# Software-pipeline reorder across the gpsimd, scalar, vector and tensor engines: bias and logit PSUM banks changed, expert-bias matmul and expert-sum folds moved between steps, layernorm root moved one step earlier

A Trainium2 kernel in raw Bass, reviewed for correctness before it was run.

## The reference

~~~python
import numpy as np
import jax
import jax.numpy as jnp
def _softmax(x, axis=-1):
    return jax.nn.softmax(x, axis=axis)
def _gelu(x):
    return jax.nn.gelu(x, approximate=True)
def _silu(x):
    return jax.nn.silu(x)
def _sigmoid(x):
    return jax.nn.sigmoid(x)
def _layernorm(x, axis=-1, eps=1e-05):
    m = jnp.mean(x, axis=axis, keepdims=True)
    v = jnp.var(x, axis=axis, keepdims=True)
    return (x - m) / jnp.sqrt(v + eps)
def _scatter_add(tgt, idx, src, axis=0):
    return tgt.at[idx].add(src)
def _segment_sum(src, seg, n):
    return jax.ops.segment_sum(src, seg, n)
kernel_name = 'mk_adaln_d1_jaxref_r8_0735a8'
def setup_inputs(seed: int=0):
    np.random.seed(seed)
    _w = jnp.asarray
    def _L0_attn_setup():
        import jax, jax.numpy as jnp
        import numpy as np
        B, T, D = (4, 512, 128)
        def _ssm(v, A, C):
            decay = jax.nn.sigmoid(A)
            vT = jnp.swapaxes(v, 0, 1)
            def step(h, vt):
                h = decay * h + vt
                return (h, h)
            h0 = jnp.zeros(vT.shape[1:], dtype=v.dtype)
            _, hs = jax.lax.scan(step, h0, vT)
            return jnp.swapaxes(hs, 0, 1) * C
        key = jax.random.key(seed)
        ks = jax.random.split(key, 7)
        s_in = 1.0 / np.sqrt(D)
        return {'x': jax.random.normal(ks[0], (B, T, D), dtype=jnp.float32), 'W_in': jax.random.uniform(ks[1], (D, 2 * D), jnp.float32, -s_in, s_in), 'b_in': jax.random.uniform(ks[2], (2 * D,), jnp.float32, -s_in, s_in), 'A': jax.random.normal(ks[3], (D,), dtype=jnp.float32), 'C': jax.random.normal(ks[4], (D,), dtype=jnp.float32), 'W_out': jax.random.uniform(ks[5], (D, D), jnp.float32, -s_in, s_in), 'b_out': jax.random.uniform(ks[6], (D,), jnp.float32, -s_in, s_in)}
    _L0_attn_in = _L0_attn_setup()
    def _L0_ffn_setup():
        import jax, jax.numpy as jnp
        import numpy as np
        THRESHOLD = 0.1
        key = jax.random.key(seed)
        k1, k2, k3 = jax.random.split(key, 3)
        B, S, D, E = (4, 512, 128, 8)
        inputs = jax.random.normal(k1, (B, S, D), dtype=jnp.float32)
        gate_w = jax.random.normal(k2, (D, E), dtype=jnp.float32) * 0.02
        gate_b = jnp.zeros((E,), dtype=jnp.float32)
        expert_w = jax.random.normal(k3, (E, D, D), dtype=jnp.float32) * 0.02
        expert_b = jnp.zeros((E, D), dtype=jnp.float32)
        return {'inputs': inputs, 'gate_w': gate_w, 'gate_b': gate_b, 'expert_w': expert_w, 'expert_b': expert_b}
    _L0_ffn_in = _L0_ffn_setup()
    _L0_c = _w((lambda *s: np.random.randn(*s).astype(np.float32) * 0.05)(8, 128))
    _L0_wmod = _w((lambda *s: np.random.randn(*s).astype(np.float32) * 0.05)(128, 6 * 128) * 128 ** (-0.5))
    _d = {'L0_attn_x': _L0_attn_in['x'], 'L0_attn_W_in': _L0_attn_in['W_in'], 'L0_attn_b_in': _L0_attn_in['b_in'], 'L0_attn_A': _L0_attn_in['A'], 'L0_attn_C': _L0_attn_in['C'], 'L0_attn_W_out': _L0_attn_in['W_out'], 'L0_attn_b_out': _L0_attn_in['b_out'], 'L0_ffn_gate_w': _L0_ffn_in['gate_w'], 'L0_ffn_gate_b': _L0_ffn_in['gate_b'], 'L0_ffn_expert_w': _L0_ffn_in['expert_w'], 'L0_ffn_expert_b': _L0_ffn_in['expert_b'], 'L0_c': _L0_c, 'L0_wmod': _L0_wmod}
    _x0 = _d['L0_attn_x']
    _d['L0_attn_x'] = jax.random.normal(jax.random.fold_in(jax.random.key(seed), 1), (8, 1024, 128), dtype=_x0.dtype)
    del _x0
    return _d
def reference(L0_attn_x, L0_attn_W_in, L0_attn_b_in, L0_attn_A, L0_attn_C, L0_attn_W_out, L0_attn_b_out, L0_ffn_gate_w, L0_ffn_gate_b, L0_ffn_expert_w, L0_ffn_expert_b, L0_c, L0_wmod):
    def _L0_attn_ref(x, W_in, b_in, A, C, W_out, b_out):
        import jax, jax.numpy as jnp
        import numpy as np
        B, T, D = (4, 512, 128)
        def _ssm(v, A, C):
            decay = jax.nn.sigmoid(A)
            vT = jnp.swapaxes(v, 0, 1)
            def step(h, vt):
                h = decay * h + vt
                return (h, h)
            h0 = jnp.zeros(vT.shape[1:], dtype=v.dtype)
            _, hs = jax.lax.scan(step, h0, vT)
            return jnp.swapaxes(hs, 0, 1) * C
        proj = x @ W_in + b_in
        v, gate = jnp.split(proj, 2, axis=-1)
        gate = jax.nn.sigmoid(gate)
        y = gate * _ssm(v, A, C)
        return y @ W_out + b_out
    def _L0_ffn_ref(inputs, gate_w, gate_b, expert_w, expert_b):
        import jax, jax.numpy as jnp
        import numpy as np
        THRESHOLD = 0.1
        d = inputs.shape[-1]
        x = inputs.reshape(-1, d)
        gate_logits = jax.nn.softmax(x @ gate_w + gate_b, axis=-1)
        selected = (gate_logits >= THRESHOLD).astype(x.dtype)
        weights = gate_logits * selected
        wsum = jnp.sum(weights, axis=-1, keepdims=True)
        weights = weights / jnp.where(wsum == 0, jnp.ones_like(wsum), wsum)
        E = expert_w.shape[0]
        out = jnp.zeros((x.shape[0], expert_w.shape[-1]), dtype=x.dtype)
        for e in range(E):
            out = out + weights[:, e:e + 1] * (x @ expert_w[e] + expert_b[e])
        return out.reshape(*inputs.shape[:-1], out.shape[-1])
    x = L0_attn_x
    mod = (_silu(L0_c) @ L0_wmod).reshape(L0_c.shape[0], 6, 1, -1)
    sa, ca, ga, sb, cb, gb = (mod[:, 0], mod[:, 1], mod[:, 2], mod[:, 3], mod[:, 4], mod[:, 5])
    ga = (2 * (ga >= 0) - 1) * jnp.maximum(jnp.abs(ga), 0.25)
    gb = (2 * (gb >= 0) - 1) * jnp.maximum(jnp.abs(gb), 0.25)
    h = _layernorm(x, axis=-1) * (1 + ca) + sa
    x = x + ga * _L0_attn_ref(h, L0_attn_W_in, L0_attn_b_in, L0_attn_A, L0_attn_C, L0_attn_W_out, L0_attn_b_out)
    h = _layernorm(x, axis=-1) * (1 + cb) + sb
    x = x + gb * _L0_ffn_ref(h, L0_ffn_gate_w, L0_ffn_gate_b, L0_ffn_expert_w, L0_ffn_expert_b)
    return x
_drawn_inputs = setup_inputs
def setup_inputs(seed=0):
    import zlib
    import numpy as np
    out = dict(_drawn_inputs(seed))
    spreads = {'L0_ffn_gate_b': (0.0, 0.8), 'L0_ffn_expert_b': (0.0, 0.777)}
    factors = {'L0_attn_b_in': 3.692, 'L0_attn_b_out': 4.289, 'L0_ffn_gate_w': 4.616}
    for name, (base, spread) in spreads.items():
        noise = np.random.default_rng([zlib.crc32(name.encode()), seed]).standard_normal(out[name].shape)
        drawn = base * np.exp(spread * noise) if base else spread * noise
        out[name] = jnp.asarray(drawn.astype(out[name].dtype))
    for name, factor in factors.items():
        out[name] = (out[name] * factor).astype(out[name].dtype)
    return out
~~~

## The kernel before

This version passed the check below.

Parts that the change does not touch are left out, as marked.

~~~python
from contextlib import ExitStack
import concourse.bass as bass
from concourse import mybir
F32 = mybir.dt.float32
F32R = mybir.dt.float32r
BF16 = mybir.dt.bfloat16
I32 = mybir.dt.int32
ALU = mybir.AluOpType
ACT = mybir.ActivationFunctionType
AX = mybir.AxisListType
P = 128
TILES = 4
GROUP = TILES * P
LN_EPS = 1e-5
THRESHOLD = 0.1
GATE_FLOOR = 0.25
RSQRT_SEED = float(0x5F3759DF)
SLOTS = 4
RING = 4
HALVES = 8
DVE_HALF = 7
PART = 32
def adaln_kernel(nc, x_d, w_in_d, b_in_d, a_d, c_skip_d, w_out_d, b_out_d, gate_w_d, gate_b_d,
# ... lines 24 to 29 left out
    TE = TILES * experts
# ... lines 31 to 33 left out
    with ExitStack() as ctx:
        def sb(name, shape, dt=F32):
            return ctx.enter_context(nc.sbuf_tensor(name, shape, dt))
        def bank(name):
            return ctx.enter_context(nc.psum_tensor(name, [P, 512], F32))
        def sem(name):
            return ctx.enter_context(nc.semaphore(name))
# ... lines 41 to 184 left out
        block = ctx.enter_context(nc.Block())
        def steps(eng, step, first, last):
            for s in range(first, first_looped):
                step(s, 0)
# ... lines 189 to 193 left out
        def wait_apart(eng, *waits):
            waits = [(semaphore, v if isinstance(v, int) else eng.to_reg(v)) for semaphore, v in waits]
            eng.wait_ge(ident_ready, 1)
            for semaphore, value in waits:
                eng.wait_ge(semaphore, value)
        def tile(buf, slot, j):
            return buf[:, slot, j * P:(j + 1) * P]
        def by_tile(ap):
            return ap.rearrange("p (j n) -> p j n", j=TILES)
        def slot_of(buf, g):
# ... lines 204 to 207 left out
        def _(sp):
# ... lines 209 to 211 left out
            def load(g):
                sp.dma_start(slot_of(x_in, g), x_g[g]).then_inc(x_loaded, 16)
            def refill(g):
                arrived(g + SLOTS - 1)
                wait_apart(sp, (x1_ready, g + 1))
                sp.dma_start(slot_of(x_in, g), x_g[g + SLOTS]).then_inc(x_loaded, 16)
            def store(g):
                wait_apart(sp, (out_ready, g + 1))
                sp.dma_start(out_g[g], slot_of(x1, g)).then_inc(out_sent, 16)
                sp.wait_ge(out_sent, 16 * (g + 1))
                sp.sem_inc(x1_free, 1)
# ... lines 223 to 238 left out
            with sp.Fori(groups - SLOTS - head, groups) as g:
                store(g)
            sp.wait_ge(out_sent, 16 * groups)
        @block.gpsimd
        def _(pool):
            nc.gpsimd.memset(ident[:, :], 0.0).then_inc(ident_zero, 1)
            nc.gpsimd.memset(expert_b[:, :], 0.0).then_inc(zeroed, 1)
            pool.wait_ge(ident_zero, 1)
            nc.gpsimd.affine_select(out=ident[:, :], in_=ident[:, :], compare_op=ALU.not_equal,
                                    fill=1.0, base=0, pattern=[[-1, P]],
                                    channel_multiplier=1).then_inc(ident_ready, 1)
# ... lines 250 to 252 left out
            nc.gpsimd.memset(pick_bf[:, :, :], 0.0).then_inc(zeroed, 1)
            def norm(src, slot_src, dst, pair, col):
                for j in range(TILES):
                    last = nc.gpsimd.tensor_scalar(
                        tile(dst, pair % 2, j), tile(src, slot_src, j),
                        neg_mean[:, pair % 2, col + j:col + j + 1],
                        rstd[:, pair % 2, col + j:col + j + 1], ALU.add, ALU.mult)
                return last
            def fold(g, t, q):
                for k in (2 * t, 2 * t + 1):
                    pool.wait_ge(e_used[k % RING], 2 * g + k // RING + 1 + 2 * q)
                nc.gpsimd.tensor_tensor(z[:, g % 2, t, 0:4, :], z[:, g % 2, t, 0:4, :],
                                        z[:, g % 2, t, 4:8, :], ALU.add).then_inc(pair_added, 1)
            def step(s, i):
                q = SLOTS * i
                g1, g0, gt = s + 1, s, s - 1
                E, T = 0 <= g0 < groups, 0 <= gt < groups
                if T:
                    fold(gt, 2, q)
                if g1 >= 2:
                    if g1 < groups:
                        wait_apart(pool, (rstd_ready, g1 + 3 + q), (x1t_ready, g1 - 1 + q))
                else:
                    pool.wait_ge(rstd_ready, g1 + 3)
                if 0 <= g1 < groups:
                    norm(x1, g1 % SLOTS, xn2, g1, 0).then_inc(xn2_ready, 1)
                if E:
                    fold(g0, 0, q)
                if T:
                    wait_apart(pool, (mix_ready, gt + 1 + q))
                    if gt == 0:
                        pool.wait_ge(gb_ready, 1)
                    b = gt // per_batch + (SLOTS // per_batch) * i
                    nc.gpsimd.tensor_tensor(
                        mix_g[:, gt % 2], mix[:, gt % 2],
                        gb_all[:, bass.ds(b, 1), :].to_broadcast([P, TILES, P]),
                        ALU.mult).then_inc(mixg_ready, 1)
                if 0 <= g1 + 2 < groups:
                    if g1 >= 0:
                        wait_apart(pool, (xt_ready, g1 + 1 + q))
                    norm(x_in, (g1 + 2) % SLOTS, xn1, g1, TILES).then_inc(xn1_ready, 1)
                if E:
                    fold(g0, 1, q)
                    pool.wait_ge(pair_added, 4 * g0 + 2 + 4 * q)
                    nc.gpsimd.tensor_tensor(z[:, g0 % 2, 0:2, 0:2, :], z[:, g0 % 2, 0:2, 0:2, :],
                                            z[:, g0 % 2, 0:2, 2:4, :], ALU.add).then_inc(pair_added, 1)
                if s == -3:
                    pool.wait_ge(hi_ready, 1)
                    nc.gpsimd.tensor_tensor(expert_w_lo[:, :], expert_w[:, :],
                                            expert_w_hi[:, :].bitcast(F32),
                                            ALU.subtract).then_inc(lo_ready, 1)
            steps(pool, step, -3, groups)
        @block.scalar
        def _(act):
            def column(v):
                return v.rearrange("(p o) -> p o", o=1)
            def row(v):
                return v.rearrange("(o n) -> o n", o=1)
            act.dma_start(a_col[:, :], column(a_d)).then_inc(early_in, 16)
            act.dma_start(b_gate[:, :], column(b_in_d[P:2 * P])).then_inc(early_in, 16)
            act.dma_start(c_col[:, :], column(c_skip_d)).then_inc(early_in, 16)
            act.dma_start(b_v_row[:, :], row(b_in_d[0:P])).then_inc(early_in, 16)
            act.dma_start(b_out_row[:, :], row(b_out_d).to_broadcast([batches, P])).then_inc(early_in, 16)
            act.dma_start(w_out[:, :], w_out_d).then_inc(late_in, 16)
            act.dma_start(gate_w[:, :], gate_w_d).then_inc(late_in, 16)
            act.dma_start(gate_b[:, :], row(gate_b_d).to_broadcast([P, experts])).then_inc(late_in, 16)
            for h in range(2):
                act.dma_start(
                    expert_w[:, h * 512:(h + 1) * 512].rearrange("p (e n) -> p e n", e=4),
                    expert_w_d[4 * h:4 * h + 4].rearrange("e d n -> d e n")).then_inc(late_in, 16)
            act.wait_ge(cond_in, 32)
            act.wait_ge(early_in, 16 * 6)
            nc.scalar.activation(cond_tanh[:, :], cond[:, :], ACT.Tanh, scale=0.5)
            nc.scalar.activation(a_tanh[:, :], a_col[:, :], ACT.Tanh, scale=0.5)
            nc.scalar.mul(b_gate_half[:, :], b_gate[:, :], 0.5)
            nc.scalar.mul(c_half[:, :], c_col[:, :], 0.5).then_inc(tanh_ready, 1)
            act.wait_ge(silu_t_done, 1)
            nc.scalar.mul(silu_t[:, :], bank_a[:, 0:batches], 0.5).then_inc(silu_ready, 1)
            act.wait_ge(zeroed, 1)
            for part in range(3):
                for t in range(TILES):
                    r = part * TE + t * experts
                    act.dma_start(expert_b[r:r + experts, t * P:(t + 1) * P], expert_b_d).then_inc(bias_in, 16)
            def late_prep():
                act.wait_ge(late_in, 16 * 5)
                nc.scalar.copy(expert_w_hi[:, :], expert_w[:, :]).then_inc(hi_ready, 1)
                act.wait_ge(bias_in, 16 * 3 * TILES)
                nc.scalar.copy(expert_b_parts[:, :], expert_b[:, :]).then_inc(hi_ready, 1)
                act.wait_ge(gb_done, 1)
                for h in range(2):
                    last = nc.scalar.copy(gb_all[:, 4 * h:4 * h + 4, :],
                                          ring[2 + h][:, :].rearrange("p (b n) -> p b n", b=4))
                last.then_inc(gb_ready, 1)
            def mod(k, b):
                return mod_cols[:, k, bass.ds(b, 1)]
            def weigh(g0, k, q):
                r, t, h = k % RING, k // 2, k % 2
                act.wait_ge(e_ready[r], 2 * g0 + k // RING + 1 + 2 * q)
                for e in range(4 * h, 4 * h + 4):
                    last = nc.scalar.activation(
                        z[:, g0 % 2, t, e, :], ring[r][:, (e % 4) * P:(e % 4 + 1) * P], ACT.Copy,
                        scale=wts[:, g0 % 2, t, e:e + 1])
                last.then_inc(e_used[r], 1)
            def step(s, i):
                q = SLOTS * i
                g2, g1, g0 = s + 2, s + 1, s
                bq = (SLOTS // per_batch) * i
                A, B, E = 0 <= g2 < groups, 0 <= g1 < groups, 0 <= g0 < groups
                if A:
                    if g2 == 0:
                        act.wait_ge(mod_ready, 1)
                    if g2 >= 2:
                        wait_apart(act, (xt_ready, g2 + 1 + q), (g_ready, g2 - 1 + q))
                    else:
                        act.wait_ge(xt_ready, g2 + 1)
                    b = g2 // per_batch + bq
                    nc.scalar.activation(h1_t[:, g2 % 2, :], bank_a[:, :], ACT.Identity,
                                         bias=mod(0, b), scale=mod(1, b)).then_inc(h1_ready, 1)
                if s == -2:
                    late_prep()
                if E:
                    act.wait_ge(wt_ready, g0 + 1 + q)
                    nc.scalar.copy(w_parts_t[:, g0 % 2, :], bank_g[0:3 * TE, 0:P]).then_inc(wt_copied, 1)
                    act.wait_ge(w_ready, g0 + 1 + q)
                    weigh(g0, 0, q)
                    weigh(g0, 1, q)
                if A:
                    act.wait_ge(g_ready, g2 + 1 + q)
                    if g2 >= 2:
                        act.wait_ge(y_ready, g2 - 1 + q)
                    nc.scalar.activation(gate_th[:, g2 % 2, :], bank_g[:, :], ACT.Tanh,
                                         bias=b_gate_half[:, 0:1], scale=0.5).then_inc(gate_done, 1)
                if E:
                    weigh(g0, 2, q)
                if B:
                    if g1 >= 2:
                        wait_apart(act, (x1t_ready, g1 + 1 + q), (h2_split, g1 - 1 + q),
                                   (e_ready[RING - 1], 2 * g1 - 2 + 2 * q))
                    else:
                        act.wait_ge(x1t_ready, g1 + 1)
                    b = g1 // per_batch + bq
                    nc.scalar.activation(h2_t[:, g1 % 2, :], bank_b[:, :], ACT.Identity,
                                         bias=mod(2, b), scale=mod(3, b))
                    nc.scalar.activation(h2_hi[:, g1 % 2, :], bank_b[:, :], ACT.Identity,
                                         bias=mod(2, b), scale=mod(3, b)).then_inc(h2_ready, 1)
                if E:
                    weigh(g0, 3, q)
                    weigh(g0, 4, q)
                if B:
                    act.wait_ge(sub_ready, g1 + 1 + q)
                    nc.scalar.activation(l_exp[:, :, :], l_sub[:, :, :], ACT.Exp).then_inc(exp_ready, 1)
                if E:
                    for k in range(5, DVE_HALF):
                        weigh(g0, k, q)
            steps(act, step, -2, groups - 1)
        @block.vector
        def _(dve):
            vec = nc.vector
            made = [0]
            def prep(ins):
# ... lines 413 to 415 left out
            def split_rows(src, rest, mid, dst, n):
                prep(vec.tensor_copy(dst[0:n, :], src))
                prep(vec.tensor_tensor(rest, src, dst[0:n, :], ALU.subtract))
                prep(vec.tensor_copy(dst[PART:PART + n, :], rest))
                prep(vec.tensor_copy(mid, dst[PART:PART + n, :]))
                prep(vec.tensor_tensor(rest, rest, mid, ALU.subtract))
                return vec.tensor_copy(dst[2 * PART:2 * PART + n, :], rest)
            def picks():
                one_hot = ident[0:batches, 0:batches].unsqueeze(2).to_broadcast([batches, batches, P])
                dve.wait_ge(ident_ready, 1)
                vec.tensor_copy(pick[:, :, :], one_hot)
                dve.wait_ge(zeroed, 2)
                for part in range(3):
                    last = vec.tensor_copy(pick_bf[PART * part:PART * part + batches, :, :], one_hot)
                last.then_inc(picks_ready, 1)
            def modulation():
                dve.wait_ge(mod_done, 1)
                for k, plus in ((0, 0.0), (1, 1.0), (2, 0.0), (3, 1.0)):
                    last = vec.tensor_scalar(mod_cols[:, k, :], bank_b[:, k * batches:(k + 1) * batches],
                                             plus, None, ALU.add)
                last.then_inc(mod_ready, 1)
                dve.wait_ge(mod_done, 2)
                rows = bank_v[0:batches, 0:2 * P]
# ... lines 439 to 458 left out
            def bias_parts():
                dve.wait_ge(hi_ready, 2)
                low = slice(2 * TE, 3 * TE)
                vec.tensor_tensor(expert_b_parts[low, :], expert_b[low, :],
                                  expert_b_parts[low, :].bitcast(F32), ALU.subtract) \
                    .then_inc(bias_parts_ready, 1)
            def stats(buf, g, bn, j):
                return vec.bn_stats(bn[:, j, :], tile(buf, g % SLOTS, j))
            ROOT = 11
            def root(n, pair, q):
                par = pair % 2
                if n:
                    dve.wait_ge(root_step, ROOT * (pair + 2) + n + ROOT * q)
                else:
                    dve.wait_ge(stats_done, pair + 3 + q)
# ... lines 474 to 476 left out
                elif n == 1:
                    ins = vec.tensor_scalar(half_bits[:, :], var_e[:, :].bitcast(I32), 1, None,
                                            ALU.logical_shift_right)
                elif n == 2:
                    ins = vec.tensor_scalar(guess[:, :].bitcast(I32), half_bits[:, :], -1.0, RSQRT_SEED,
                                            ALU.mult, ALU.add)
                elif n % 3 == 0:
                    ins = vec.scalar_tensor_tensor(out=guess_t[:, :], in0=guess[:, :], scalar=-0.5,
                                                   in1=guess[:, :], op0=ALU.mult, op1=ALU.mult)
                elif n % 3 == 1:
                    ins = vec.tensor_tensor(guess_t[:, :], guess_t[:, :], var_e[:, :], ALU.mult)
                else:
                    dst = rstd[:, par, :] if n == ROOT else guess[:, :]
                    ins = vec.scalar_tensor_tensor(out=dst, in0=guess_t[:, :], scalar=1.5,
                                                   in1=guess[:, :], op0=ALU.add, op1=ALU.mult)
                ins.then_inc(rstd_ready if n == ROOT else root_step, 1)
            ROUTER = 7
            def router(n, g, q):
                def before(k):
                    dve.wait_ge(router_step, ROUTER * g + k + ROUTER * q)
                spread = [P, TILES, experts]
                if n == 0:
                    dve.wait_ge(logit_ready, g + 1 + q)
                    vec.tensor_tensor(logit[:, :, :],
                                      bank_v[:, 0:TE].rearrange("p (j e) -> p j e", j=TILES),
                                      gate_b[:, :].unsqueeze(1).to_broadcast(spread),
                                      ALU.add).then_inc(logit_read, 1)
                elif n == 1:
                    dve.wait_ge(logit_read, g + 1 + q)
                    vec.tensor_reduce(l_max[:, :], logit[:, :, :], AX.X, ALU.max).then_inc(router_step, 1)
                elif n == 2:
                    before(1)
                    vec.tensor_tensor(l_sub[:, :, :], logit[:, :, :],
                                      l_max[:, :].unsqueeze(2).to_broadcast(spread),
                                      ALU.subtract).then_inc(sub_ready, 1)
                elif n == 3:
                    dve.wait_ge(exp_ready, g + 1 + q)
                    vec.tensor_reduce(l_sum[:, :], l_exp[:, :, :], AX.X, ALU.add).then_inc(router_step, 1)
                elif n == 4:
                    before(2)
                    vec.scalar_tensor_tensor(out=keep[:, :, :], in0=l_sum[:, :].unsqueeze(2).to_broadcast(spread),
                                             scalar=THRESHOLD, in1=l_exp[:, :, :],
                                             op0=ALU.mult, op1=ALU.is_le).then_inc(router_step, 1)
                elif n == 5:
                    before(3)
                    vec.tensor_tensor(w_kept[:, :, :], keep[:, :, :], l_exp[:, :, :],
                                      ALU.mult).then_inc(router_step, 1)
                elif n == 6:
                    before(4)
                    vec.tensor_reduce(w_sum[:, :], w_kept[:, :, :], AX.X, ALU.add).then_inc(router_step, 1)
                elif n == 7:
                    before(5)
# ... lines 529 to 536 left out
                elif n == 9:
                    dve.wait_ge(w_ready, g + 1 + q)
                    if g >= 1:
                        dve.wait_ge(wt_ready, g + q)
                    vec.tensor_copy(w_parts[:, 0:3:2, :],
                                    wts[:, g % 2].rearrange("p j e -> p (j e)").unsqueeze(1)
                                    .to_broadcast([P, 2, TE])).then_inc(router_step, 1)
                else:
                    before(7)
                    vec.tensor_tensor(w_parts[:, 1, :], wts[:, g % 2].rearrange("p j e -> p (j e)"),
                                      w_parts[:, 0, :].bitcast(F32), ALU.subtract).then_inc(wp_ready, 1)
            def chain(n, g, q):
                if n == 0:
                    dve.wait_ge(e_ready[3], 2 * g + 2 + 2 * q)
                    dve.wait_ge(e_used[2], 2 * g + 2 + 2 * q)
                else:
                    dve.wait_ge(chain_step, 3 * g + n + 3 * q)
                ins = vec.scalar_tensor_tensor(
                    out=z[:, g % 2, 3, 0, :], in0=ring[3][:, n * P:(n + 1) * P],
                    scalar=wts[:, g % 2, 3, 4 + n:5 + n], in1=z[:, g % 2, 3, 0, :],
                    op0=ALU.mult, op1=ALU.add)
                ins.then_inc(e_used[3] if n == 3 else chain_step, 1)
            def step(s, i):
                q = SLOTS * i
                g2, g1, gt = s + 2, s + 1, s - 1
                A, B, T = 0 <= g2 < groups, 0 <= g1 < groups, 0 <= gt < groups
                next_norm = 0 <= g2 + 2 < groups
                for n in range(ROOT + 1):
                    if B or 0 <= g1 + 2 < groups:
                        root(n, g1, q)
                    if T and 2 <= n < 6:
                        chain(n - 2, gt, q)
                    if T and n == 7:
                        dve.wait_ge(pair_added, 4 * gt + 3 + 4 * q)
                        vec.tensor_tensor(mix[:, gt % 2, 0:2, :], z[:, gt % 2, 0:2, 0, :],
                                          z[:, gt % 2, 0:2, 1, :], ALU.add)
                if T:
                    dve.wait_ge(pair_added, 4 * gt + 4 + 4 * q)
                    dve.wait_ge(e_used[3], 2 * gt + 2 + 2 * q)
                    vec.tensor_reduce(mix[:, gt % 2, 2:4, :],
                                      z[:, gt % 2, 2:4, 0:4, :].rearrange("p t e n -> p t n e"),
                                      AX.X, ALU.add).then_inc(mix_step, 1)
                    dve.wait_ge(bias_ready, gt + 1 + q)
                    dve.wait_ge(mix_step, gt + 1 + q)
                    vec.tensor_tensor(mix[:, gt % 2], mix[:, gt % 2], by_tile(bank_b[:, :]),
                                      ALU.add).then_inc(mix_ready, 1)
                if A:
                    if g2 == 0:
                        v_bias()
                    dve.wait_ge(v_ready, g2 + 1 + q)
                    if g2 % per_batch:
                        dve.wait_ge(scan_done, g2 + q)
                    vec.tensor_tensor_scan(
                        hs[:, g2 % 2, :], decay[:, 0:1].to_broadcast([P, GROUP]), bank_v[:, :],
                        hs[:, (g2 - 1) % 2, GROUP - 1:GROUP] if g2 % per_batch else 0.0,
                        ALU.mult, ALU.add).then_inc(scan_done, 1)
                    dve.wait_ge(scan_done, g2 + 1 + q)
                    dve.wait_ge(gate_done, g2 + 1 + q)
                    vec.scalar_tensor_tensor(out=y_t[:, g2 % 2, :], in0=gate_th[:, g2 % 2, :], scalar=1.0,
                                             in1=hs[:, g2 % 2, :], op0=ALU.add,
                                             op1=ALU.mult).then_inc(y_ready, 1)
                if g2 == 0:
                    out_weights()
                if g1 == 0:
                    bias_parts()
                if T:
                    dve.wait_ge(mixg_ready, gt + 1 + q)
                    vec.tensor_tensor(x1[:, gt % SLOTS, :],
                                      mix_g[:, gt % 2].rearrange("p j n -> p (j n)"),
                                      x1[:, gt % SLOTS, :], ALU.add).then_inc(out_ready, 1)
                if B:
                    dve.wait_ge(h2_ready, g1 + 1 + q)
                    vec.tensor_tensor(h2_lo[:, g1 % 2, :], h2_t[:, g1 % 2, :],
                                      h2_hi[:, g1 % 2, :].bitcast(F32),
                                      ALU.subtract).then_inc(h2_split, 1)
                if A:
                    dve.wait_ge(o_ready, g2 + 1 + q)
                    dve.wait_ge(x1_free, g2 + 1 + q)
                    vec.tensor_tensor(x1[:, g2 % SLOTS, :], bank_a[:, :], x_in[:, g2 % SLOTS, :],
                                      ALU.add).then_inc(x1_ready, 1)
                if next_norm:
                    dve.wait_ge(x_ready, g2 + 3 + q)
                todo = [(x_in, g2 + 2, bn1, j) for j in range(TILES) if next_norm]
                todo += [(x1, g2, bn2, j) for j in range(TILES) if A]
                for n in range(9):
                    if B:
                        router(n, g1, q)
                    for _ in range(3 if n == 2 else 1):
                        if todo:
                            if A and len(todo) == TILES:
                                dve.wait_ge(x1_ready, g2 + 1 + q)
                            last = stats(*todo.pop(0))
                if A or next_norm:
                    last.then_inc(bn_done, 1)
                if B:
                    router(9, g1, q)
                    router(10, g1, q)
                if A or next_norm:
                    wait_apart(dve, (bn_done, g2 + 3 + q))
                    for j in range(TILES):
                        if A:
                            last = vec.bn_aggr(mean_var[:, j, :], bn2[:, j, :])
                        if next_norm:
                            last = vec.bn_aggr(mean_var[:, TILES + j, :], bn1[:, j, :])
                    last.then_inc(stats_done, 1)
            vec.memset(mean_var[:, :, :], 1.0)
            picks()
            dve.wait_ge(tanh_ready, 1)
            vec.scalar_tensor_tensor(out=cond_silu2[:, :], in0=cond_tanh[:, :], scalar=1.0,
                                     in1=cond[:, :], op0=ALU.add, op1=ALU.mult).then_inc(silu2_ready, 1)
            step(-4, 0)
            modulation()
            steps(dve, step, -3, groups)
        @block.tensor
        def _(pe):
            mm = nc.tensor.matmul
            pe.wait_ge(ident_ready, 1)
            pe.wait_ge(silu2_ready, 1)
            nc.tensor.transpose(bank_a[:, 0:batches], cond_silu2[:, :],
                                ident[0:batches, 0:batches]).then_inc(silu_t_done, 1)
            pe.wait_ge(silu_ready, 1)
            pe.wait_ge(cond_in, 32)
            for k, section in enumerate((0, 1, 3, 4)):
                last = mm(bank_b[:, k * batches:(k + 1) * batches],
                          wmod[:, section * P:(section + 1) * P], silu_t[:, :], start=True, stop=True)
            last.then_inc(mod_done, 1)
            for k, section in enumerate((2, 5)):
                last = mm(bank_v[0:batches, k * P:(k + 1) * P], silu_t[:, :],
                          wmod[:, section * P:(section + 1) * P], start=True, stop=True)
            last.then_inc(mod_done, 1)
            def gate_rows():
                pe.wait_ge(picks_ready, 1)
                pe.wait_ge(guarded, 1)
                for k, done in ((0, ga_done), (1, gb_done)):
                    for b in range(batches):
                        last = mm(ring[2 * k + b // 4][:, (b % 4) * P:(b % 4 + 1) * P], pick[:, b, :],
                                  g_rows[:, k * P:(k + 1) * P], start=True, stop=True)
                    last.then_inc(done, 1)
            def turn(bank_x, src, par, done):
                for j in range(TILES):
                    last = nc.tensor.transpose(bank_x[:, j * P:(j + 1) * P], tile(src, par, j), ident[:, :])
                last.then_inc(done, 1)
            def half(k, g0, q):
                r, t, h = k % RING, k // 2, k % 2
                if g0 >= 1 or k >= RING:
                    pe.wait_ge(e_used[r], 2 * g0 + k // RING + 2 * q)
                cols = slice(4 * h * P, (4 * h + 4) * P)
                hi, lo = tile(h2_hi, g0 % 2, t), tile(h2_lo, g0 % 2, t)
                mm(ring[r][:, :], hi, expert_w_hi[:, cols], start=True, stop=False)
                mm(ring[r][:, :], hi, expert_w_lo[:, cols], start=False, stop=False)
                mm(ring[r][:, :], lo, expert_w_hi[:, cols], start=False, stop=True).then_inc(e_ready[r], 1)
            def step(s, i):
                q = SLOTS * i
                g2, g1, g0 = s + 2, s + 1, s
                bq = (SLOTS // per_batch) * i
                A, B, E = 0 <= g2 < groups, 0 <= g1 < groups, 0 <= g0 < groups
                if A:
                    pe.wait_ge(xn1_ready, g2 + 1 + q)
                    if g2 >= 1:
                        pe.wait_ge(x1_ready, g2 + q)
                    turn(bank_a, xn1, g2 % 2, xt_ready)
                if s == -2:
                    gate_rows()
                if s == 0:
                    pe.wait_ge(lo_ready, 1)
                    pe.wait_ge(outw_ready, 1)
                    pe.wait_ge(gb_ready, 1)
                if E:
                    pe.wait_ge(h2_split, g0 + 1 + q)
                    half(0, g0, q)
                    pe.wait_ge(wp_ready, g0 + 1 + q)
                    pe.wait_ge(gate_done, min(g2, groups) + q)
                    nc.tensor.transpose(bank_g[0:3 * TE, 0:P],
                                        w_parts[:, :, :].bitcast(F32).rearrange("p a b -> p (a b)"),
                                        ident[:, :]).then_inc(wt_ready, 1)
                    half(1, g0, q)
                if A:
                    pe.wait_ge(h1_ready, g2 + 1 + q)
                    if g2 == 0:
                        pe.wait_ge(early_in, 16 * 6)
                        pe.wait_ge(v_bias_ready, 1)
                    if g0 >= 0:
                        pe.wait_ge(logit_read, g0 + 1 + q)
                    mm(bank_v[:, :], b_v_parts[:, :], ones_bf[:, :], start=True, stop=False)
                    mm(bank_v[:, :], w_in[:, 0:P], h1_t[:, g2 % 2, :], start=False,
                       stop=True).then_inc(v_ready, 1)
                    if g0 >= 0:
                        pe.wait_ge(wt_copied, g0 + 1 + q)
                    mm(bank_g[:, :], w_in[:, P:2 * P], h1_t[:, g2 % 2, :], start=True,
                       stop=True).then_inc(g_ready, 1)
                if E:
                    half(2, g0, q)
                    half(3, g0, q)
                if B:
                    pe.wait_ge(xn2_ready, g1 + 1 + q)
                    if g0 >= 1:
                        pe.wait_ge(mix_ready, g0 + q)
                    turn(bank_b, xn2, g1 % 2, x1t_ready)
                if A:
                    pe.wait_ge(y_ready, g2 + 1 + q)
                    if g2 == 0:
                        pe.wait_ge(outw_ready, 1)
                    b = g2 // per_batch + bq
                    mm(bank_a[:, :], pick_bf[:, bass.ds(b, 1), :].rearrange("p b n -> p (b n)"),
                       gab_parts[:, :].unsqueeze(1).to_broadcast([3 * PART, TILES, P]),
                       start=True, stop=False)
                    for j in range(TILES):
                        last = mm(bank_a[:, j * P:(j + 1) * P], tile(y_t, g2 % 2, j),
                                  w_outg[:, bass.ds(b, 1), :].rearrange("p b n -> p (b n)"),
                                  start=False, stop=(j == TILES - 1))
                    last.then_inc(o_ready, 1)
                if E:
                    half(4, g0, q)
                if B:
                    pe.wait_ge(h2_ready, g1 + 1 + q)
                    if A:
                        pe.wait_ge(scan_done, g2 + 1 + q)
                    else:
                        pe.wait_ge(logit_read, g1)
                    for j in range(TILES):
                        last = mm(bank_v[:, j * experts:(j + 1) * experts], tile(h2_t, g1 % 2, j),
                                  gate_w[:, :], start=True, stop=True)
                    last.then_inc(logit_ready, 1)
                if E:
                    half(5, g0, q)
                    pe.wait_ge(wt_copied, g0 + 1 + q)
                    if s == 0:
                        pe.wait_ge(bias_parts_ready, 1)
                    if not B:
                        pe.wait_ge(mix_ready, g0)
                    mm(bank_b[:, :], w_parts_t[:, g0 % 2, :], expert_b_parts[:, :], start=True,
                       stop=True).then_inc(bias_ready, 1)
                    half(6, g0, q)
                    half(7, g0, q)
            steps(pe, step, -2, groups - 1)
_INS = ["L0_attn_x", "L0_attn_W_in", "L0_attn_b_in", "L0_attn_A", "L0_attn_C", "L0_attn_W_out",
        "L0_attn_b_out", "L0_ffn_gate_w", "L0_ffn_gate_b", "L0_ffn_expert_w", "L0_ffn_expert_b",
        "L0_c", "L0_wmod"]
_OUTS = [((8, 1024, 128), "float32")]
def kernel(**inputs):
    import numpy as _np
# ... lines 778 to 782 left out
    for name in _INS:
        a = _np.ascontiguousarray(inputs[name])
        arrays[f"in_{name}_dram"] = a
        args.append(nc.dram_tensor(f"in_{name}_dram", a.shape, _mybir.dt.from_np(a.dtype), kind="ExternalInput").ap())
    for i, (shape, dtype) in enumerate(_OUTS):
        dt = _mybir.dt.from_np(_np.dtype(dtype))
        args.append(nc.dram_tensor(f"out_{i}_dram", shape, dt, kind="ExternalOutput").ap())
# ... lines 790 to 793 left out
~~~

## The change

The rewrite shortens the critical path of each pipeline step. The reciprocal root for a pair now runs at the end of the vector step that gathered its statistics, interleaved with the router, so both norms can start first thing in the next gpsimd step. Gate logits move from `bank_v` to `bank_b`. The expert-bias matmul moves to `bank_a`, one step later, which extends the tensor engine by one step. Scalar and tensor work is re-sequenced so that h2, the gate and the weighted expert copies arrive in the order their consumers need.

~~~diff
--- before.py
+++ after.py
@@ -266,19 +266,19 @@
             def step(s, i):
                 q = SLOTS * i
                 g1, g0, gt = s + 1, s, s - 1
                 E, T = 0 <= g0 < groups, 0 <= gt < groups
-                if T:
-                    fold(gt, 2, q)
                 if g1 >= 2:
                     if g1 < groups:
                         wait_apart(pool, (rstd_ready, g1 + 3 + q), (x1t_ready, g1 - 1 + q))
                 else:
                     pool.wait_ge(rstd_ready, g1 + 3)
                 if 0 <= g1 < groups:
                     norm(x1, g1 % SLOTS, xn2, g1, 0).then_inc(xn2_ready, 1)
-                if E:
-                    fold(g0, 0, q)
+                if 0 <= g1 + 2 < groups:
+                    if g1 >= 0:
+                        wait_apart(pool, (xt_ready, g1 + 1 + q))
+                    norm(x_in, (g1 + 2) % SLOTS, xn1, g1, TILES).then_inc(xn1_ready, 1)
                 if T:
                     wait_apart(pool, (mix_ready, gt + 1 + q))
                     if gt == 0:
                         pool.wait_ge(gb_ready, 1)
@@ -286,17 +286,15 @@
                     nc.gpsimd.tensor_tensor(
                         mix_g[:, gt % 2], mix[:, gt % 2],
                         gb_all[:, bass.ds(b, 1), :].to_broadcast([P, TILES, P]),
                         ALU.mult).then_inc(mixg_ready, 1)
-                if 0 <= g1 + 2 < groups:
-                    if g1 >= 0:
-                        wait_apart(pool, (xt_ready, g1 + 1 + q))
-                    norm(x_in, (g1 + 2) % SLOTS, xn1, g1, TILES).then_inc(xn1_ready, 1)
-                if E:
+                if E:
+                    fold(g0, 0, q)
                     fold(g0, 1, q)
                     pool.wait_ge(pair_added, 4 * g0 + 2 + 4 * q)
                     nc.gpsimd.tensor_tensor(z[:, g0 % 2, 0:2, 0:2, :], z[:, g0 % 2, 0:2, 0:2, :],
                                             z[:, g0 % 2, 0:2, 2:4, :], ALU.add).then_inc(pair_added, 1)
+                    fold(g0, 2, q)
                 if s == -3:
                     pool.wait_ge(hi_ready, 1)
                     nc.gpsimd.tensor_tensor(expert_w_lo[:, :], expert_w[:, :],
                                             expert_w_hi[:, :].bitcast(F32),
@@ -370,21 +368,10 @@
                                          bias=mod(0, b), scale=mod(1, b)).then_inc(h1_ready, 1)
                 if s == -2:
                     late_prep()
                 if E:
-                    act.wait_ge(wt_ready, g0 + 1 + q)
-                    nc.scalar.copy(w_parts_t[:, g0 % 2, :], bank_g[0:3 * TE, 0:P]).then_inc(wt_copied, 1)
                     act.wait_ge(w_ready, g0 + 1 + q)
                     weigh(g0, 0, q)
-                    weigh(g0, 1, q)
-                if A:
-                    act.wait_ge(g_ready, g2 + 1 + q)
-                    if g2 >= 2:
-                        act.wait_ge(y_ready, g2 - 1 + q)
-                    nc.scalar.activation(gate_th[:, g2 % 2, :], bank_g[:, :], ACT.Tanh,
-                                         bias=b_gate_half[:, 0:1], scale=0.5).then_inc(gate_done, 1)
-                if E:
-                    weigh(g0, 2, q)
                 if B:
                     if g1 >= 2:
                         wait_apart(act, (x1t_ready, g1 + 1 + q), (h2_split, g1 - 1 + q),
                                    (e_ready[RING - 1], 2 * g1 - 2 + 2 * q))
@@ -395,16 +382,27 @@
                                          bias=mod(2, b), scale=mod(3, b))
                     nc.scalar.activation(h2_hi[:, g1 % 2, :], bank_b[:, :], ACT.Identity,
                                          bias=mod(2, b), scale=mod(3, b)).then_inc(h2_ready, 1)
                 if E:
+                    weigh(g0, 1, q)
+                if A:
+                    act.wait_ge(g_ready, g2 + 1 + q)
+                    if g2 >= 2:
+                        act.wait_ge(y_ready, g2 - 1 + q)
+                    nc.scalar.activation(gate_th[:, g2 % 2, :], bank_g[:, :], ACT.Tanh,
+                                         bias=b_gate_half[:, 0:1], scale=0.5).then_inc(gate_done, 1)
+                if E:
+                    weigh(g0, 2, q)
                     weigh(g0, 3, q)
                     weigh(g0, 4, q)
+                    weigh(g0, 5, q)
+                    act.wait_ge(wt_ready, g0 + 1 + q)
+                    nc.scalar.copy(w_parts_t[:, g0 % 2, :], bank_g[0:3 * TE, 0:P]).then_inc(wt_copied, 1)
                 if B:
                     act.wait_ge(sub_ready, g1 + 1 + q)
                     nc.scalar.activation(l_exp[:, :, :], l_sub[:, :, :], ACT.Exp).then_inc(exp_ready, 1)
                 if E:
-                    for k in range(5, DVE_HALF):
-                        weigh(g0, k, q)
+                    weigh(g0, 6, q)
             steps(act, step, -2, groups - 1)
         @block.vector
         def _(dve):
             vec = nc.vector
@@ -497,9 +495,9 @@
                 spread = [P, TILES, experts]
                 if n == 0:
                     dve.wait_ge(logit_ready, g + 1 + q)
                     vec.tensor_tensor(logit[:, :, :],
-                                      bank_v[:, 0:TE].rearrange("p (j e) -> p j e", j=TILES),
+                                      bank_b[:, 0:TE].rearrange("p (j e) -> p j e", j=TILES),
                                       gate_b[:, :].unsqueeze(1).to_broadcast(spread),
                                       ALU.add).then_inc(logit_read, 1)
                 elif n == 1:
                     dve.wait_ge(logit_read, g + 1 + q)
@@ -560,26 +558,23 @@
                 q = SLOTS * i
                 g2, g1, gt = s + 2, s + 1, s - 1
                 A, B, T = 0 <= g2 < groups, 0 <= g1 < groups, 0 <= gt < groups
                 next_norm = 0 <= g2 + 2 < groups
-                for n in range(ROOT + 1):
-                    if B or 0 <= g1 + 2 < groups:
-                        root(n, g1, q)
-                    if T and 2 <= n < 6:
-                        chain(n - 2, gt, q)
-                    if T and n == 7:
-                        dve.wait_ge(pair_added, 4 * gt + 3 + 4 * q)
-                        vec.tensor_tensor(mix[:, gt % 2, 0:2, :], z[:, gt % 2, 0:2, 0, :],
-                                          z[:, gt % 2, 0:2, 1, :], ALU.add)
                 if T:
+                    for n in range(4):
+                        chain(n, gt, q)
+                        if n == 0:
+                            dve.wait_ge(pair_added, 4 * gt + 3 + 4 * q)
+                            vec.tensor_tensor(mix[:, gt % 2, 0:2, :], z[:, gt % 2, 0:2, 0, :],
+                                              z[:, gt % 2, 0:2, 1, :], ALU.add)
                     dve.wait_ge(pair_added, 4 * gt + 4 + 4 * q)
                     dve.wait_ge(e_used[3], 2 * gt + 2 + 2 * q)
                     vec.tensor_reduce(mix[:, gt % 2, 2:4, :],
                                       z[:, gt % 2, 2:4, 0:4, :].rearrange("p t e n -> p t n e"),
                                       AX.X, ALU.add).then_inc(mix_step, 1)
                     dve.wait_ge(bias_ready, gt + 1 + q)
                     dve.wait_ge(mix_step, gt + 1 + q)
-                    vec.tensor_tensor(mix[:, gt % 2], mix[:, gt % 2], by_tile(bank_b[:, :]),
+                    vec.tensor_tensor(mix[:, gt % 2], mix[:, gt % 2], by_tile(bank_a[:, :]),
                                       ALU.add).then_inc(mix_ready, 1)
                 if A:
                     if g2 == 0:
                         v_bias()
@@ -589,8 +584,13 @@
                     vec.tensor_tensor_scan(
                         hs[:, g2 % 2, :], decay[:, 0:1].to_broadcast([P, GROUP]), bank_v[:, :],
                         hs[:, (g2 - 1) % 2, GROUP - 1:GROUP] if g2 % per_batch else 0.0,
                         ALU.mult, ALU.add).then_inc(scan_done, 1)
+                if next_norm:
+                    dve.wait_ge(x_ready, g2 + 3 + q)
+                    for j in range(TILES):
+                        last = stats(x_in, g2 + 2, bn1, j)
+                if A:
                     dve.wait_ge(scan_done, g2 + 1 + q)
                     dve.wait_ge(gate_done, g2 + 1 + q)
                     vec.scalar_tensor_tensor(out=y_t[:, g2 % 2, :], in0=gate_th[:, g2 % 2, :], scalar=1.0,
                                              in1=hs[:, g2 % 2, :], op0=ALU.add,
@@ -598,48 +598,47 @@
                 if g2 == 0:
                     out_weights()
                 if g1 == 0:
                     bias_parts()
+                if B:
+                    dve.wait_ge(h2_ready, g1 + 1 + q)
+                    vec.tensor_tensor(h2_lo[:, g1 % 2, :], h2_t[:, g1 % 2, :],
+                                      h2_hi[:, g1 % 2, :].bitcast(F32),
+                                      ALU.subtract).then_inc(h2_split, 1)
                 if T:
                     dve.wait_ge(mixg_ready, gt + 1 + q)
                     vec.tensor_tensor(x1[:, gt % SLOTS, :],
                                       mix_g[:, gt % 2].rearrange("p j n -> p (j n)"),
                                       x1[:, gt % SLOTS, :], ALU.add).then_inc(out_ready, 1)
-                if B:
-                    dve.wait_ge(h2_ready, g1 + 1 + q)
-                    vec.tensor_tensor(h2_lo[:, g1 % 2, :], h2_t[:, g1 % 2, :],
-                                      h2_hi[:, g1 % 2, :].bitcast(F32),
-                                      ALU.subtract).then_inc(h2_split, 1)
                 if A:
                     dve.wait_ge(o_ready, g2 + 1 + q)
                     dve.wait_ge(x1_free, g2 + 1 + q)
                     vec.tensor_tensor(x1[:, g2 % SLOTS, :], bank_a[:, :], x_in[:, g2 % SLOTS, :],
                                       ALU.add).then_inc(x1_ready, 1)
-                if next_norm:
-                    dve.wait_ge(x_ready, g2 + 3 + q)
-                todo = [(x_in, g2 + 2, bn1, j) for j in range(TILES) if next_norm]
-                todo += [(x1, g2, bn2, j) for j in range(TILES) if A]
-                for n in range(9):
                     if B:
-                        router(n, g1, q)
-                    for _ in range(3 if n == 2 else 1):
-                        if todo:
-                            if A and len(todo) == TILES:
-                                dve.wait_ge(x1_ready, g2 + 1 + q)
-                            last = stats(*todo.pop(0))
+                        router(0, g1, q)
+                    dve.wait_ge(x1_ready, g2 + 1 + q)
+                    for j in range(TILES):
+                        last = stats(x1, g2, bn2, j)
+                elif B:
+                    router(0, g1, q)
                 if A or next_norm:
                     last.then_inc(bn_done, 1)
                 if B:
-                    router(9, g1, q)
-                    router(10, g1, q)
+                    router(1, g1, q)
                 if A or next_norm:
                     wait_apart(dve, (bn_done, g2 + 3 + q))
                     for j in range(TILES):
                         if A:
                             last = vec.bn_aggr(mean_var[:, j, :], bn2[:, j, :])
                         if next_norm:
                             last = vec.bn_aggr(mean_var[:, TILES + j, :], bn1[:, j, :])
                     last.then_inc(stats_done, 1)
+                for n in range(ROOT + 1):
+                    if B and 2 <= n + 2 < 11:
+                        router(n + 2, g1, q)
+                    if A or next_norm:
+                        root(n, g2, q)
             vec.memset(mean_var[:, :, :], 1.0)
             picks()
             dve.wait_ge(tanh_ready, 1)
             vec.scalar_tensor_tensor(out=cond_silu2[:, :], in0=cond_tanh[:, :], scalar=1.0,
@@ -686,11 +685,11 @@
                 mm(ring[r][:, :], hi, expert_w_lo[:, cols], start=False, stop=False)
                 mm(ring[r][:, :], lo, expert_w_hi[:, cols], start=False, stop=True).then_inc(e_ready[r], 1)
             def step(s, i):
                 q = SLOTS * i
-                g2, g1, g0 = s + 2, s + 1, s
+                g2, g1, g0, gt = s + 2, s + 1, s, s - 1
                 bq = (SLOTS // per_batch) * i
-                A, B, E = 0 <= g2 < groups, 0 <= g1 < groups, 0 <= g0 < groups
+                A, B, E, T = 0 <= g2 < groups, 0 <= g1 < groups, 0 <= g0 < groups, 0 <= gt < groups
                 if A:
                     pe.wait_ge(xn1_ready, g2 + 1 + q)
                     if g2 >= 1:
                         pe.wait_ge(x1_ready, g2 + q)
@@ -703,36 +702,50 @@
                     pe.wait_ge(gb_ready, 1)
                 if E:
                     pe.wait_ge(h2_split, g0 + 1 + q)
                     half(0, g0, q)
-                    pe.wait_ge(wp_ready, g0 + 1 + q)
-                    pe.wait_ge(gate_done, min(g2, groups) + q)
-                    nc.tensor.transpose(bank_g[0:3 * TE, 0:P],
-                                        w_parts[:, :, :].bitcast(F32).rearrange("p a b -> p (a b)"),
-                                        ident[:, :]).then_inc(wt_ready, 1)
-                    half(1, g0, q)
                 if A:
                     pe.wait_ge(h1_ready, g2 + 1 + q)
                     if g2 == 0:
                         pe.wait_ge(early_in, 16 * 6)
                         pe.wait_ge(v_bias_ready, 1)
-                    if g0 >= 0:
-                        pe.wait_ge(logit_read, g0 + 1 + q)
+                    if g2 >= 1:
+                        pe.wait_ge(scan_done, g2 + q)
                     mm(bank_v[:, :], b_v_parts[:, :], ones_bf[:, :], start=True, stop=False)
                     mm(bank_v[:, :], w_in[:, 0:P], h1_t[:, g2 % 2, :], start=False,
                        stop=True).then_inc(v_ready, 1)
-                    if g0 >= 0:
-                        pe.wait_ge(wt_copied, g0 + 1 + q)
+                if T:
+                    pe.wait_ge(wt_copied, gt + 1 + q)
+                    if gt == 0:
+                        pe.wait_ge(bias_parts_ready, 1)
+                    if not A:
+                        pe.wait_ge(x1_ready, groups)
+                        pe.wait_ge(mix_ready, gt)
+                    mm(bank_a[:, :], w_parts_t[:, gt % 2, :], expert_b_parts[:, :], start=True,
+                       stop=True).then_inc(bias_ready, 1)
+                if E:
+                    half(1, g0, q)
+                if B:
+                    pe.wait_ge(xn2_ready, g1 + 1 + q)
+                    if g1 >= 1:
+                        pe.wait_ge(logit_read, g1 + q)
+                    turn(bank_b, xn2, g1 % 2, x1t_ready)
+                if A:
+                    if g0 >= 1:
+                        pe.wait_ge(wt_copied, g0 + q)
                     mm(bank_g[:, :], w_in[:, P:2 * P], h1_t[:, g2 % 2, :], start=True,
                        stop=True).then_inc(g_ready, 1)
                 if E:
                     half(2, g0, q)
+                if B:
+                    pe.wait_ge(h2_ready, g1 + 1 + q)
+                    for j in range(TILES):
+                        last = mm(bank_b[:, j * experts:(j + 1) * experts], tile(h2_t, g1 % 2, j),
+                                  gate_w[:, :], start=True, stop=True)
+                    last.then_inc(logit_ready, 1)
+                if E:
                     half(3, g0, q)
-                if B:
-                    pe.wait_ge(xn2_ready, g1 + 1 + q)
-                    if g0 >= 1:
-                        pe.wait_ge(mix_ready, g0 + q)
-                    turn(bank_b, xn2, g1 % 2, x1t_ready)
+                    half(4, g0, q)
                 if A:
                     pe.wait_ge(y_ready, g2 + 1 + q)
                     if g2 == 0:
                         pe.wait_ge(outw_ready, 1)
@@ -745,31 +758,17 @@
                                   w_outg[:, bass.ds(b, 1), :].rearrange("p b n -> p (b n)"),
                                   start=False, stop=(j == TILES - 1))
                     last.then_inc(o_ready, 1)
                 if E:
-                    half(4, g0, q)
-                if B:
-                    pe.wait_ge(h2_ready, g1 + 1 + q)
-                    if A:
-                        pe.wait_ge(scan_done, g2 + 1 + q)
-                    else:
-                        pe.wait_ge(logit_read, g1)
-                    for j in range(TILES):
-                        last = mm(bank_v[:, j * experts:(j + 1) * experts], tile(h2_t, g1 % 2, j),
-                                  gate_w[:, :], start=True, stop=True)
-                    last.then_inc(logit_ready, 1)
-                if E:
                     half(5, g0, q)
-                    pe.wait_ge(wt_copied, g0 + 1 + q)
-                    if s == 0:
-                        pe.wait_ge(bias_parts_ready, 1)
-                    if not B:
-                        pe.wait_ge(mix_ready, g0)
-                    mm(bank_b[:, :], w_parts_t[:, g0 % 2, :], expert_b_parts[:, :], start=True,
-                       stop=True).then_inc(bias_ready, 1)
+                    pe.wait_ge(wp_ready, g0 + 1 + q)
+                    pe.wait_ge(gate_done, min(g2 + 1, groups) + q)
+                    nc.tensor.transpose(bank_g[0:3 * TE, 0:P],
+                                        w_parts[:, :, :].bitcast(F32).rearrange("p a b -> p (a b)"),
+                                        ident[:, :]).then_inc(wt_ready, 1)
                     half(6, g0, q)
                     half(7, g0, q)
-            steps(pe, step, -2, groups - 1)
+            steps(pe, step, -2, groups)
 _INS = ["L0_attn_x", "L0_attn_W_in", "L0_attn_b_in", "L0_attn_A", "L0_attn_C", "L0_attn_W_out",
         "L0_attn_b_out", "L0_ffn_gate_w", "L0_ffn_gate_b", "L0_ffn_expert_w", "L0_ffn_expert_b",
         "L0_c", "L0_wmod"]
 _OUTS = [((8, 1024, 128), "float32")]
~~~

## The check

The check is the build for the chip, then a run in the instruction-level simulator with its race detector on. The run must end, and the outputs must be finite and agree with the reference within bounds. The ways it can end:

A. it passes
B. a data race: two accesses to the same memory (SBUF, PSUM or DRAM) that nothing orders, a PSUM bank conflict among them
C. a semaphore race: a wait that different increments can meet, or an increment or clear that is not ordered with a wait and can change what the wait sees
D. deadlock or hang: instructions wait on each other for ever, whether the build finds the cycle, the simulator stops, or the run times out
E. NaN or inf turns up in an output or on the way
F. wrong values: finite, but they differ from the reference by more than the check allows
G. a read of memory that was never written or still holds another tile's data, or an access out of bounds
H. the build refuses the kernel: no space, an operand or instruction that the hardware rules do not allow, or a check of the builder such as low-precision accumulation
I. the chip stops the program with an error

## The review, before the run

With 16 groups, the tensor engine now runs s = -2..16. The new `T` block covers gt = 0..15, which matches the vector engine's 16 waits on `bias_ready`.

**bank_a (three users per step).**
- `turn(bank_a, xn1…)` waits `x1_ready, g2`.
- The bias matmul follows the `h1_ready, g2 + 1` wait, so the scalar read is done.
- The output matmul waits `y_ready, g2 + 1`. The vector engine issues y(g2) after the `mix` add that reads `bank_a` in the same step, so that read is ordered too.
- At s = 14, 15, 16 `A` is false. The added waits `x1_ready, groups` and `mix_ready, gt` (13, 14, 15) cover the last output and the previous bias.

**bank_b.** The sequence is turn, then h2 read (`h2_ready`), then logits, then `logit_read`, then the next turn, which waits `logit_read, g1`. The prologue's modulation read is covered through `mod_ready` and `h1_ready`.

**bank_v.** In the pipeline steps it now holds only v. `scan_done, g2` guards the overwrite.

**bank_g.**
- The gate matmul waits `wt_copied, g0`, so the previous transpose has been copied.
- The transpose waits `gate_done, min(g2 + 1, groups)`. The +1 is right because this step's gate matmul now precedes it; at s = 14 the value is 16.
- For s = -1 and 0 the previous gate read is implied by `y_ready`.

**w_parts and w_parts_t.** Router 9 waits `wt_ready, g`. The scalar copy of g0 waits for a transpose that follows bias(g0-1), so bias(g0-2) no longer reads that half.

**neg_mean and rstd.** `root(n, g2)` now overwrites parity g2%2 one step earlier. The readers are xn2(g2-2) and xn1(g2), both in gpsimd step s-1. The vector engine has already passed `o_ready, g2 + 1`, which traces through h1 and xt to `xn1_ready` for g2; xn2 precedes it in gpsimd order. Steps -4 and -3 have no previous user.

**z and wts.** Scalar writes for g0 wait `w_ready, g0 + 1`, produced in vector step g0-1 after mix(g0-2) and its `pair_added` waits. The early `weigh(g0, 0, q)` keeps this guard.

**Counts.**
- `pair_added` remains fold 0, fold 1, pair add, fold 2, that is 4g+1 to 4g+4.
- Root runs for pairs -2..15, 18 times, so `rstd_ready` reaches `g1 + 3` as before.
- Router 0, 1, then 2..10 (n = 0..8) keeps its order, and `router_step` still takes seven increments per group.
- `e_used[3]` still alternates scalar and vector through the ring waits.
- `last` is set before each `bn_done` increment, including step -4.

**Cycles.**
- Router 3 waits for the exp, now behind `weigh(g0, 5, q)` and the transposed-weight copy. Those need halves up to 5, y(g2), `gate_done` and `wp_ready` of g0, all produced earlier in the vector order.
- gpsimd's fold 2 delays the next xn2 but needs only weigh 4 and 5 of the earlier step.
- Half 3 needs chain(g0-1), first in the vector step.
- Tail steps 14 to 16 drain without an absent producer.

**Least trusted place.** `dve.wait_ge(x_ready, g2 + 3 + q)` now precedes `out_ready` of gt in the same step. The sync engine signals group s+4 at the start of refill(s+1). If the omitted loop puts store(s-1) before that refill, the two engines would wait on each other. The natural order, from when `x1_ready` and `out_ready` appear, is R0 R1 R2 S0 R3 S1. Then only store(s-2) precedes refill(s+1), and its `out_ready` came in vector step s-1, so there is no cycle. Without `head` and the loop body, this is inferred.

**Numerics and shapes.** The same operations act on the same shapes. Logits read only the 32 columns that were written, each by a complete matmul. The bias matmul fills all of `bank_a` with `start=True`.

Chances: A 0.84, B 0.04, C 0.02, D 0.06, E 0.01, F 0.01, G 0.01, H 0.01, I 0.00.

Forecast: A

## The result

The version passed the check.

## Which parts matter

Each of these was run through the same check:

- the change without its part at lines 299 to 406 (from `if s == -3:`) of the kernel before: deadlocked ("DeadlockException: Deadlock detected! / simulate(): machine quiescent with 45 timeline(s) still parked — deadlock: /   core 0 I-1256: parked on SemWait { wait: SyncWait { sync_type: semaphore, id: 137, ant_name: Some("gate_done"), wait_mode: sem_ge_imm, wait_value: Some(3), wait_reg: None }, receive_overhead_ns: 7 }")
- the change without its part at lines 602 to 628 (from `if T:`) of the kernel before: failed with a data race ("RaceCondition: Single-core race (core 0) / WRITE(bn1) without proper synchronization with prior op WRITE(bn1) which is DVE instruction #7, but this WRITE is only synchronized with DVE instructions through #0. / Prior Instruction I-1030 : DVE BNStats wait:S[x_ready]>=1 out=[dt.float32@bn1_set:[[24, 128], [1, 6]]] in=[dt.float32@x_in_set:[[2048, 128], [1, 128]]] ")
- the change without its part at lines 718 to 771 (from `if g0 >= 0:`) of the kernel before: deadlocked ("DeadlockException: Deadlock detected! / simulate(): machine quiescent with 51 timeline(s) still parked — deadlock: /   core 0 I-1288: parked on SemWait { wait: SyncWait { sync_type: semaphore, id: 137, ant_name: Some("gate_done"), wait_mode: sem_ge_imm, wait_value: Some(3), wait_reg: None }, receive_overhead_ns: 7 }")

## Why

The version passed, so the new order holds under the race detector. The dependences below are read from the code unless a run is named.

**The scalar engine's order against the transposed weights.** The tensor engine now issues the `bank_g` transpose near the end of its step, after the logits and after `half(5, g0, q)`. The scalar engine therefore has to place `act.wait_ge(wt_ready, g0 + 1 + q)` after h2 and the gate, and it does.

The run without the part at lines 299 to 406 puts the old scalar order back. That part also holds the new `fold(g0, 2, q)`. At s = 0 that scalar order stops at `wt_ready` 1, ahead of both the gate and h2. The tensor engine stops earlier in its own order, at the logits' `pe.wait_ge(h2_ready, g1 + 1 + q)` with value 2, and the transpose lies after that. The vector engine waits at `dve.wait_ge(gate_done, g2 + 1 + q)` with g2 = 2, which is the value 3 the tool printed. The missing fold cannot be the first stop, because its count is needed only at s = 1.

**The tensor engine's matching half.** Without lines 718 to 771, the early transpose and `half(1, g0, q)` are gone and the new ones are absent. Nothing increments `wt_ready`, so the scalar copy that would increment `wt_copied` cannot run. The tensor engine holds at s = 0: its restored order waits `wt_copied` 1 before the gate matmul and before the turn of `bank_b`. The scalar engine holds at `act.wait_ge(x1t_ready, g1 + 1)` with value 2, which needs that turn and lies ahead of the gate. The only `gate_done` wait left is the vector engine's, so the printed value 3 is again g2 = 2. This run shows that the parts depend on each other; it does not test the new waits one by one.

**bn1.** The new code writes it once per step, in the early `stats(x_in, g2 + 2, bn1, j)`. The next step's write follows `wait_apart(dve, (bn_done, g2 + 3 + q))` and the `stats_done` wait in `root(0, g2, q)`. Without lines 602 to 628 the old `todo` loop stayed beside the early statistics, and the detector reported two unordered writes of `bn1`. So two writes by one engine do need a wait here.

**bank_a, three users per step.** `x1_ready, g2` guards the turn. `h1_ready, g2 + 1` guards the bias matmul. The output matmul waits `y_ready, g2 + 1`, and y follows the mix read of `bank_a` in vector order.

In the tail `A` is false and those waits vanish. At s = 14, `pe.wait_ge(x1_ready, groups)` keeps the bias of group 13 off the output of group 15. `h2_split` 15 does not cover this, because the vector engine issues it before that x1 add. At s = 16, `pe.wait_ge(mix_ready, gt)` with value 15 keeps bias 15 off the bank that mix 14 reads; `E` is false there and no other wait covers it. Dropping either wait should give a race (not run).

**Waits backed by others.** `logit_read, g1` before `turn(bank_b, …)` is also implied by `xn2_ready, g1 + 1`, since root(g1) follows router 0 in the earlier vector step. While `A` is true, `y_ready` already implies `gate_done, g2 + 1`.

**Counts.** Root runs for pairs -2 to 15, so `rstd_ready` reaches 18, the largest value gpsimd waits for. The tensor engine's added step supplies the sixteenth `bias_ready`. Leaving its bound at `groups - 1` should strand the vector engine (not run alone).

**Not settled.** The sync engine's loop is left out, so only the pass shows that the earlier `x_ready` wait closes no cycle. No run removed a single new wait.

## On a chip

The pass gives no measured time, so any gain from the new order is open; nothing shown measures it. The Trainium skill's page "VectorE: DVE Perf Modes" warns that on trn2 dense semaphore increments from several engines can deadlock; in this kernel several engines increment semaphores many times in each step, and no run shown here tests that on a chip.

## The review in hindsight

The forecast was right. The deciding step was treating `bank_a` as three users and then checking the tail: "The added waits `x1_ready, groups` and `mix_ready, gt` (13, 14, 15) cover the last output and the previous bias." Those are the steps where the steady-state waits disappear. The cycle check saw the exp behind the weight copy and listed what the copy needs; the run with the old scalar order deadlocked with that copy ahead of h2 and the gate.

There is one small flaw. "The +1 is right because this step's gate matmul now precedes it" presents `gate_done, min(g2 + 1, groups)` as carrying the order. While `A` is true, the `y_ready` wait earlier in the same tensor step already implies it, and when `A` is false the old bound gives the same value. The review did not sort the waits that carry the order from the redundant ones.

The doubt about `x_ready` was fairly marked as inferred, and the pass closed it.

## What to carry to other kernels

When a producer moves later within a step, check that every engine's wait for it moves behind whatever that producer itself needs. Here the new tensor order combined with the old scalar order deadlocked.
When work moves to an earlier place in a step, make sure that the old copy is gone: two `bn1` writes on one engine, with no wait for the first before the second, were reported as a race.
